# A change to a kernel

A Trainium2 kernel in raw Bass. Each change is traced through the code before it is run; then its result is given, and at the end why.

## The inputs

The reference program's inputs, by name, type and shape:

~~~text
x: float32 [4, 512, 128]
ctx_1024: float32 [4, 32, 128]
L0_attn_gate_w: float32 [128, 1, 7]
L0_attn_gate_b: float32 [128]
L0_attn_cand_w: float32 [128, 1, 7]
L0_attn_cand_b: float32 [128]
L0_attn_log_decay: float32 [128]
L0_attn_out_w: float32 [128, 128]
L0_attn_out_b: float32 [128]
L0_attn_norm_w: float32 [128]
L0_xattn_ln1_g: float32 [128]
L0_xattn_ln1_b: float32 [128]
L0_xattn_ln2_g: float32 [128]
L0_xattn_ln2_b: float32 [128]
L0_xattn_Wq: float32 [128, 1024]
L0_xattn_Wkv: float32 [128, 2048]
L0_xattn_Wo: float32 [1024, 128]
L0_ffn_Wq: float32 [128, 128]
L0_ffn_bq: float32 [128]
L0_ffn_Wk: float32 [128, 128]
L0_ffn_bk: float32 [128]
L0_ffn_Wv: float32 [128, 128]
L0_ffn_bv: float32 [128]
L0_ffn_Wo: float32 [128, 128]
L0_ffn_bo: float32 [128]
L0_ffn_router_w: float32 [128, 1]
L0_ffn_router_b: float32 [1]
L0_ffn_W1: float32 [4, 128, 512]
L0_ffn_b1: float32 [4, 512]
L0_ffn_W2: float32 [4, 512, 128]
L0_ffn_b2: float32 [4, 128]
L0_ffn_ln1_g: float32 [128]
L0_ffn_ln1_b: float32 [128]
L0_ffn_ln2_g: float32 [128]
L0_ffn_ln2_b: float32 [128]
L1_attn_norm1_w: float32 [128]
L1_attn_norm2_w: float32 [128]
L1_attn_conv_w: float32 [128, 4]
L1_attn_conv_b: float32 [128]
L1_attn_wq: float32 [128, 128]
L1_attn_wk: float32 [128, 128]
L1_attn_wv: float32 [128, 128]
L1_attn_wb: float32 [128, 16]
L1_attn_wa: float32 [128, 16]
L1_attn_wo: float32 [128, 128]
L1_attn_wg: float32 [128, 345]
L1_attn_wu: float32 [128, 345]
L1_attn_wd: float32 [345, 128]
L1_xattn_Wq: float32 [128, 128]
L1_xattn_bq: float32 [128]
L1_xattn_Wk: float32 [128, 128]
L1_xattn_bk: float32 [128]
L1_xattn_Wv: float32 [128, 128]
L1_xattn_bv: float32 [128]
L1_xattn_Wo: float32 [128, 128]
L1_xattn_bo: float32 [128]
L1_ffn_ln1_w: float32 [128]
L1_ffn_ln2_w: float32 [128]
L1_ffn_wqkv: float32 [192, 128]
L1_ffn_wo: float32 [128, 128]
L1_ffn_gate_w: float32 [8, 128]
L1_ffn_w13: float32 [8, 512, 128]
L1_ffn_w2: float32 [8, 128, 256]
~~~

## The kernel

This version passes the check below. Parts that the changes do not touch are left out, as marked.

~~~python
from contextlib import ExitStack
import numpy as np
import concourse.bass as bass
from concourse import mybir
ALU = mybir.AluOpType
ACT = mybir.ActivationFunctionType
AX = mybir.AxisListType
F32 = mybir.dt.float32
I32 = mybir.dt.int32
BF16 = mybir.dt.bfloat16
B, T, D = 4, 512, 128
H, HD = 16, 8
# ... lines 13 to 25 left out
CB = 16
# ... lines 27 to 33 left out
for _n, _w in (("gate_w", 7), ("cand_w", 7), ("gate_b", 1), ("cand_b", 1), ("log_decay", 1), ("out_b", 1),
               ("norm_w", 1), ("x_ln1_g", 1), ("x_ln1_b", 1), ("x_ln2_g", 1), ("x_ln2_b", 1), ("f_bq", 1),
               ("f_bk", 1), ("f_bo", 1), ("router_b", 1), ("f_b1", 16), ("f_b2", 4), ("f_ln1_g", 1),
               ("f_ln1_b", 1), ("f_ln2_g", 1), ("f_ln2_b", 1), ("norm1_w", 1), ("norm2_w", 1), ("conv_w", 4),
               ("conv_b", 1), ("c_bq", 1), ("c_bk", 1), ("c_bv", 1), ("c_bo", 1), ("m_ln1_w", 1), ("m_ln2_w", 1),
               ("eps_attn", 1), ("eps5", 1), ("eps6", 1), ("four", 1), ("head_mask", 16), ("tie_rank", 32)):
# ... lines 40 to 46 stand in the diff
    "wD": (("g_wq", 128), ("g_wk", 128), ("g_wv", 128), ("g_wb", 128), ("g_wa", 128), ("pick_k", 256), ("pick_v", 128),
           ("head_one", 128), ("head_pick", 32), ("o_s", 2048), ("wg", FI),
# ... lines 49 to 54 left out
def program(nc, xT, ctxT, vecs, groups, out, stages=6):
    ctx = ExitStack()
    with ctx:
# ... lines 58 to 60 left out
        def sem(name):
            if name not in sem_of:
                sem_of[name] = ctx.enter_context(nc.semaphore(name))
            return sem_of[name]
        vec = sb("vec", NVEC)
        x_cur = sb("x_cur", B * T).rearrange("p (b t) -> p b t", b=B)
        x_aux = sb("x_aux", B * T).rearrange("p (b t) -> p b t", b=B)
        cent = sb("cent", B * T).rearrange("p (b t) -> p b t", b=B)
        dev = sb("dev", B * T).rearrange("p (b t) -> p b t", b=B)
        ctx_in = sb("ctx_in", B * S)
        ctx_ln = sb("ctx_ln", B * S)
        stat = sb("stat", 64)
        width = {g: sum(w for _, w in cols) for g, cols in GROUPS.items()}
# ... lines 74 to 79 stand in the diff
        for g, cols in GROUPS.items():
            at = 0
            for n, w in cols:
                wt[n] = place[g][:, at:at + w]
# ... lines 84 to 87 left out
        ps = ctx.enter_context(nc.psum_tensor("ps", [128, 8, 512], F32))
        def v(name, i=0, n=1):
            c = VEC[name][0] + i
            return vec[:, c:c + n]
        class Carve:
            def __init__(self):
                self.at = 0
# ... lines 95 to 97 left out
                assert self.at <= arena_cols, self.at
                return a
# ... lines 100 to 196 stand in the diff
            ins.then_inc(sem("dve_link"), 1)
            e.wait_ge(sem("dve_link"), link_count[0])
        def load_first(e):
            for g in ("wB", "wC", "wM0", "wE", "wF"):
                e.dma_start(place[g][:, 0:width[g]], groups[g]).then_inc(sem("load_" + g), 16)
# ... lines 202 to 207 left out
        y1 = cv(B * T).rearrange("p (b t) -> p b t", b=B)
        decay = stat[:, 63:64]
        diag = cv(TAPS * D).rearrange("p (k n) -> p k n", k=TAPS)
        PB = B - 1
# ... lines 212 to 217 stand in the diff
        sp_steps += [load_x, load_first]
        n_ctx = make_norm([(ctx_in[:, :], ctx_ln[:, :], B * S, 3)], [(sem("load_ctx"), 16)], gain="x_ln1_g",
                          bias="x_ln1_b", other_table=True)
        def b1_dve(e):
            e.memset(x_pad[:, :, 0:P], 0.0)
            e.memset(x_pad[:, :, P + T:], 0.0).then_inc(sem("b1_pad"), 1)
            e.wait_ge(sem("b1_pad"), 1)
            e.wait_ge(sem("load_vec"), 16)
            e.wait_ge(sem("load_xpad"), 16)
            for n, (acc, w, b0) in enumerate(((cand, "cand_w", 0), (gate, "gate_w", PB))):
                for k in range(TAPS):
                    src = x_pad[:, b0:, k:k + T]
                    if k == 0:
                        e.tensor_scalar(acc[:, b0:, :], src, v(w, k), None, ALU.mult).then_inc(sem(f"tap{n}"), 1)
                    else:
# ... lines 233 to 239 stand in the diff
                link(e, e.tensor_tensor(gate[:, b, :], gate[:, b, :], cand[:, b, :], ALU.mult))
                e.wait_ge(sem("b1_decay"), 1)
                e.tensor_tensor_scan(hid[:, b, :], decay.to_broadcast([128, T]), gate[:, b, :], 0.0, ALU.mult,
                                     ALU.add).then_inc(sem("b1_scan"), 1)
            for b in range(B):
# ... lines 245 to 251 stand in the diff
            e.activation(decay, v("log_decay"), ACT.Exp).then_inc(sem("b1_decay"), 1)
            for b in range(B):
                if b < PB:
                    e.wait_ge(sem("b1_gate"), b + 1)
                    e.activation(gate[:, b, :], ps[:, 4 + b, :], ACT.Sigmoid, bias=v("gate_b"))
                else:
                    e.wait_ge(sem("tap1"), TAPS)
# ... lines 259 to 272 stand in the diff
                for k in range(TAPS):
                    if b == 0:
                        e.wait_ge(sem("b1_diag"), k + 1)
# ... lines 276 to 282 stand in the diff
                    e.wait_ge(sem("norm_cent"), 1)
                e.matmul(ps[:, b, :], wt["out_w"], hid[:, b, :], start=True, stop=True).then_inc(sem("b1_proj"), 1)
        pool_steps.append(b1_pool)
# ... lines 286 to 307 stand in the diff
            x_pt = c(4 * 4 * T).rearrange("p (s k q) -> p s k q", s=4, k=4)
            x_ptc = c(2 * T).rearrange("p (s q) -> p s q", s=2)
# ... lines 310 to 359 left out
            def b2_pe(e):
# ... lines 361 to 363 left out
                def proj(what, n):
                    b, hp = divmod(n, 8)
                    e.wait_ge(*n_lat.done(b))
# ... lines 367 to 385 left out
                def transposes(P):
# ... lines 387 to 397 left out
                    e.transpose(ps[0:2 * S, 6, q * 128:q * 128 + 128], x_prob[:, P % 3, T:T + 2 * S],
                                ident).then_inc(sem("ctx_turned"), 1)
# ... lines 400 to 426 left out
                e.wait_ge(*n_ctx.done(0))
# ... lines 428 to 439 left out
                e.wait_ge(*n_lat.done(0))
# ... lines 441 to 480 left out
            def b2_act(e):
# ... lines 482 to 487 left out
                def exp(P, r):
# ... lines 489 to 492 left out
                    e.activation(prob_of(P, r).rearrange("p (a k) -> p a k", a=2), score_banks(r), ACT.Exp,
                                 bias=x_neg[:, at_:at_ + 1], accum_out=x_sums[:, at_:at_ + 1]).then_inc(sem("exp_done"), 1)
# ... lines 495 to 501 left out
                e.wait_ge(*b1_done)
# ... lines 503 to 521 left out
            def b2_dve(e):
                e.wait_ge(*b1_done)
# ... lines 524 to 557 left out
                def total(b):
                    e.wait_ge(sem("b2_out"), b + 1)
                    e.tensor_tensor(x_aux[:, b, :], ps[:, 7, :], x_cur[:, b, :], ALU.add).then_inc(sem("bank7_read"), 1)
# ... lines 561 to 582 left out
            def b2_pool(e):
                e.wait_ge(*b1_done)
# ... lines 585 to 594 left out
            pe_steps.append(b2_pe)
            act_steps.append(b2_act)
# ... lines 597 to 603 stand in the diff
            SC = HD ** -0.5
# ... lines 605 to 611 left out
            packs = [[c(H * T // 2).bitcast(BF16).rearrange("p (h t) -> p h t", h=H) for _ in range(2)]
                     for _ in range(2)]
# ... lines 614 to 628 left out
            (score, max_done, score2, exp_done, m_split, m_rows, part_done, written, b7_read, split_q, split_k,
             parts_out) = (
                sem(f"{tag}_{x}") for x in ("score", "max", "score2", "exp", "m_split", "m_rows", "part", "written",
# ... lines 632 to 656 left out
            def pe(e):
# ... lines 658 to 681 left out
                def out(b):
                    e.wait_ge(ot_done, batches_0 + b + 1)
                    e.wait_ge(b7_read, at7["out", b, 0] - 1)
                    e.matmul(ps[:, 7, :], wt[wo], ot, start=True, stop=True).then_inc(written, 1)
# ... lines 686 to 747 left out
            def act(e):
                e.wait_ge(parts_out, 16 * 8)
                for hg in range(4):
                    pack(e, 0, 1, hg)
                for step in range(STEPS):
                    G, u = step // 16, step % 16
                    if u == 7 and 1 <= G <= NG:
                        e.wait_ge(m_turned, groups_0 + G)
                        if G >= 3:
                            e.wait_ge(m_rows, 16 * (G - 2))
                        e.copy(m_sb[:, (G - 1) % 2, :], ps[0:12, 6, :]).then_inc(m_copied, 1)
                    if u == 8 and 1 <= G <= NG:
                        e.wait_ge(m_copied, groups_0 + G)
                        if G >= 2:
                            e.wait_ge(m_rows, 16 * (G - 1))
                        e.dma_start(q_pack[(G - 1) // 4 % 2][ROWS:ROWS + 3, group_w(G - 1), :],
                                    m_sb[:, (G - 1) % 2, :]).then_inc(m_rows, 16)
                    m = step - LAG
                    if 0 <= m < 16 * NG:
                        e.wait_ge(score2, m + 1)
                        if m >= 8:
                            e.wait_ge(part_done, (m - 8) // 4 + 1)
                        q0 = u // 4 * 128 if causal else 0
                        e.activation(p_t[:, m % 8, q0:T], ps[:, S1 + m % S2, q0:T], ACT.Exp).then_inc(exp_done, 1)
# ... lines 772 to 790 left out
            def dve(e):
                def qk(b, j):
# ... lines 793 to 797 left out
                    if rope:
# ... lines 799 to 801 left out
                        if j % 2:
                            e.wait_ge(b7_read, at7["qk", b, j])
                            e.tensor_tensor(dev[:, j - 1, :], dev[:, j - 1, :], dev[:, j, :],
                                            ALU.add).then_inc(qk_ready, 1)
# ... lines 806 to 829 left out
                for step in range(STEPS):
# ... lines 831 to 856 left out
                    if G % 4 == 1 and G // 4 < B and u == 0:
# ... lines 858 to 864 left out
                        if bias_v:
                            bias = wt[bias_v].rearrange("p (h d) -> p h d", h=H).unsqueeze(1).to_broadcast(
                                [128, 4, H, HD])
                            e.tensor_tensor(out_v, in_v, bias, ALU.add).then_inc(b7_read, 1)
# ... lines 869 to 872 left out
            def pool(e):
# ... lines 874 to 879 left out
                def split_max(G):
# ... lines 881 to 887 left out
                    e.tensor_tensor(m_rest, m_t, pad[:, 0], ALU.subtract).then_inc(m_split, 1)
# ... lines 889 to 891 left out
                    e.tensor_tensor(pad[:, 2], m_rest, pad[:, 1], ALU.subtract).then_inc(m_split, 1)
# ... lines 893 to 911 left out
            def sp(e):
                for b in range(B):
                    for i, ready in ((0, 1), (1, 3), (2, 4)):
                        for w in range(2):
                            e.wait_ge((split_q, split_k)[w], 4 * b + ready)
# ... lines 917 to 932 left out
            pe_steps.append(pe)
            act_steps.append(act)
            dve_steps.append(dve)
# ... lines 936 to 938 left out
        if stages >= 3:
# ... lines 940 to 946 stand in the diff
            key, key_f, key_c = c(T), c(T), c(T)
            key_i = c(T).bitcast(I32)
            W1, W2 = wt["W1"], wt["W2"]
            NI = E0 * C0
            def moe_pe(e):
                e.wait_ge(sem("load_wM0"), 16)
                def route(b):
                    e.wait_ge(*n3.done(b))
                    if b == 0:
                        e.wait_ge(*n3.done(3))
# ... lines 957 to 960 left out
                def down(b, i):
                    e.wait_ge(sem("relu_gated"), b * NI + i + 1)
                    if i == 0 and b >= 2:
                        e.wait_ge(sem("b3_sum"), b - 1)
# ... lines 965 to 979 left out
            def moe_act(e):
                for n in range(B * NI):
# ... lines 982 to 984 left out
                    e.activation(act_r[:, n % 4, :], ps[:, n % 4, :], ACT.Relu,
                                 bias=v("f_b1", n % NI)).then_inc(sem("relu_done"), 1)
# ... lines 987 to 993 left out
            def moe_dve(e):
# ... lines 995 to 1011 left out
                def total(b):
# ... lines 1013 to 1020 left out
                    i.then_inc(sem("b3_sum"), 1)
# ... lines 1022 to 1029 left out
            def moe_sp(e):
                e.wait_ge(sem("b2_out"), B)
                e.dma_start(reg1[:, 0:width["wD"]], groups["wD"]).then_inc(sem("load_wD"), 16)
# ... lines 1033 to 1037 left out
                e.dma_start(reg2[:, 0:width["wM1"]], groups["wM1"]).then_inc(sem("load_wM1"), 16)
            pe_steps.append(moe_pe)
            act_steps.append(moe_act)
# ... lines 1041 to 1052 stand in the diff
            s_in = sem(tag + "_gated") if weight else s_prod
            extra = extra or {}
            R = rows
            def pe(e):
                if load:
                    e.wait_ge(sem("load_" + load), 16)
                e.wait_ge(*src_done[B - 1])
                for step in extra.get("pe_first", ()):
                    step(e)
                for b in range(B):
                    for i in range(per + 2):
                        n = b * per + i
                        if i < per:
                            if n >= 2:
                                e.wait_ge(s_silu, n - 1)
                                e.wait_ge(s_prod, n - 1)
                            e.matmul(ps[0:R, n % 2, :], w_gate(i), src[:, b, :], start=True, stop=True)
                            e.matmul(ps[0:R, 2 + n % 2, :], w_up(i), src[:, b, :], start=True,
                                     stop=True).then_inc(s_up, 1)
                        if i >= 2:
                            m = n - 2
                            e.wait_ge(s_in, m + 1)
                            if i == 2 and b >= 2:
                                e.wait_ge(sem(tag + "_sum"), b - 1)
                            e.matmul(ps[:, 4 + b % 2, :], w_down(i - 2), act_r[0:R, m % 4, :], start=(i == 2),
                                     stop=(i == per + 1)).then_inc(s_down, 1)
                        if "pe" in extra:
                            extra["pe"](e, b, i)
            def act(e):
                for step in extra.get("act_first", ()):
                    step(e)
                for n in range(B * per):
                    e.wait_ge(s_up, n + 1)
                    if n >= 4:
                        e.wait_ge(s_down, n - 3)
                    e.activation(act_r[0:R, n % 4, :], ps[0:R, n % 2, :], ACT.Silu).then_inc(s_silu, 1)
                    if "act" in extra:
                        extra["act"](e, n // per, n % per)
            def dve(e):
                for step in extra.get("dve_first", ()):
                    step(e)
                for b in range(B):
                    for i in range(per):
                        n = b * per + i
                        e.wait_ge(s_silu, n + 1)
                        e.tensor_tensor(act_r[0:R, n % 4, :], act_r[0:R, n % 4, :], ps[0:R, 2 + n % 2, :],
                                        ALU.mult).then_inc(s_prod, 1)
                        if "dve" in extra:
                            extra["dve"](e, b, i)
                    e.wait_ge(s_down, (b + 1) * per)
                    extra["total"](e, b).then_inc(sem(tag + "_sum"), 1)
# ... lines 1104 to 1117 left out
        if stages >= 4:
# ... lines 1119 to 1140 left out
            g_w, g_u, g_ke = (reg2[:, a * B * T:(a + 1) * B * T] for a in range(3))
            g_gamma, g_gq = o_all, dev.rearrange("p b t -> p (b t)")
            g_pq = (xa_flat, o_all[:, 0:3 * M], hist_flat[:, BL * M:BL * M + 2 * M], o_all[:, 3 * M:4 * M])
            OC = CB * BL * 32
            prod_o = [reg2[:, a * OC:(a + 1) * OC] for a in range(2)]
            neg_delta = reg2[:, T * HD:T * (HD + 4)].rearrange("p (n i j) -> p n i j", i=BL, j=4)
            o_tok = o_all.rearrange("p (t j) -> p t j", j=4)
            PADW = CTAPS - 1
# ... lines 1149 to 1156 stand in the diff
            PICKS = 33
            READY = {x: n_ + 1 for n_, x in enumerate(("gamma", "ke", "gq", "w", "u", "q0", "q1", "q2", "q3"))}
# ... lines 1159 to 1164 left out
            def b4_pe(e):
                e.wait_ge(sem("load_wD"), 16)
                e.wait_ge(sem("b4_xc"), 1)
                def proj(w, bank, b):
                    e.matmul(ps[:, bank, :], wt[w], x_aux[:, b, :], start=True, stop=True).then_inc(sem("b4_proj"), 1)
# ... lines 1170 to 1227 left out
            def b4_act(e):
                e.wait_ge(sem("b4_conv"), CTAPS)
                e.activation(x_aux[:, :, :], x_aux[:, :, :], ACT.Silu, bias=v("conv_b")).then_inc(sem("b4_xc"), 1)
                e.wait_ge(sem("b4_proj"), B)
                e.activation(split_i(g_alpha), tokens_by_i(ps[:, 0:B, :]), ACT.Sigmoid,
                             bias=v("four")).then_inc(sem("b4_act_read"), 1)
# ... lines 1234 to 1236 left out
                for n_, (sq, r, first) in enumerate(((k_sq, r_k, 2 * B), (q_sq, r_q, 4 * B))):
                    for b in range(B):
                        e.wait_ge(sem("b4_proj"), first + b + 1)
                        e.activation(sq[:, b * T:b * T + T], ps[:, b, :], ACT.Square).then_inc(sem("b4_square"), 1)
                    for b in range(B):
                        x, done = r[:, b * T:b * T + T], n_ * B + b + 1
                        e.wait_ge(sem("b4_sum"), done)
                        e.activation(x, ps[:, 4 + b, :], ACT.Ln, bias=v("eps6")).then_inc(sem("b4_ln"), 1)
                        e.wait_ge(sem("b4_ln"), done)
                        e.activation(x, x, ACT.Exp, scale=-0.5).then_inc(sem("b4_rlen"), 1)
# ... lines 1247 to 1265 left out
                for n_ in range(NB):
                    for a, js in enumerate(halves):
                        if n_:
                            e.wait_ge(state[a], n_)
                        e.activation(rank1[:, n_ % 2, js, :, BL], hist[:, n_, js, :], ACT.Copy,
                                     scale=gamma[:, n_:n_ + 1]).then_inc(carry[a], 1)
                    if n_ < PICKS - QK:
                        picked(QK + n_)
            def b4_dve(e):
                link(e, e.memset(xp[:, :, 0:PADW], 0.0))
                for b in range(B):
                    e.wait_ge(*n4.done(b))
# ... lines 1278 to 1324 left out
                for x in (g_w, g_u):
                    x_ = by_i(x)
                    for i in range(1, BL):
                        for s_ in range(1, i + 1):
# ... lines 1329 to 1332 left out
                            if i == s_ == BL - 1:
                                o.then_inc(sem("b4_ready"), 1)
                                e.wait_ge(sem("b4_ready"), READY["w" if x is g_w else "u"])
# ... lines 1336 to 1350 left out
                for n_ in range(NB):
# ... lines 1352 to 1356 left out
                    slot = n_ % (2 * CB)
# ... lines 1358 to 1364 left out
                    for a, js in enumerate(halves):
                        e.wait_ge(scan[a], 3 * n_ + 1)
                        e.tensor_reduce(neg_delta[:, n_, :, js], terms[:, slot, :, js, :], AX.X,
                                        ALU.add).then_inc(scan[a], 1)
# ... lines 1369 to 1375 left out
                    for a, js in enumerate(halves):
                        e.wait_ge(scan[a], 3 * n_ + 3)
                        e.wait_ge(carry[a], n_ + 1)
                        e.tensor_reduce(hist[:, n_ + 1, js, :], rank1[:, n_ % 2, js, :, :], AX.X,
                                        ALU.add).then_inc(state[a], 1)
                e.wait_ge(sem("b4_out"), OUT_OPS * (NCB - 2))
                outputs(e, NCB - 1, sem("b4_last_out"), 0)
                for b in range(B):
                    e.wait_ge(sem("b4_mix"), b + 1)
                    e.tensor_tensor(x_aux[:, b, :], ps[:, b, :], x_cur[:, b, :], ALU.add).then_inc(sem("b4_h"), 1)
# ... lines 1386 to 1430 left out
            def b4_pe2(e):
                e.wait_ge(sem("b4_ready"), READY["u"])
                for ch in range(NCB):
# ... lines 1434 to 1438 left out
                    for b in range(B):
                        for j in range(4):
                            i = e.matmul(ps[:, b, cols_], wt["o_s"][:, (b * 4 + j) * 128:(b * 4 + j + 1) * 128],
# ... lines 1442 to 1444 left out
            pe_steps += [b4_pe, b4_pe2]
            act_steps.append(b4_act)
            dve_steps.append(b4_dve)
            pool_steps.append(b4_pool)
            c = Carve()
            hn = c(B * T).rearrange("p (b t) -> p b t", b=B)
# ... lines 1451 to 1457 stand in the diff
            gated("b4f", FC, FW, hn, [n.done(b) for b in range(B)],
# ... lines 1459 to 1465 stand in the diff
            qc = c(B * T).rearrange("p (b t) -> p b t", b=B)
# ... lines 1467 to 1473 left out
            fin5 = final
            N5 = B * QB
            def b5_pe(e):
                e.wait_ge(sem("load_wE"), 16)
                e.wait_ge(*fin5.done(B - 1))
                e.wait_ge(sem("load_ctx"), 16)
                e.matmul(ps[:, 4, 0:B * S], wt["c_Wk"], ctx_in[:, :], start=True, stop=True).then_inc(sem("b5_proj"), 1)
# ... lines 1481 to 1485 left out
                for b in range(B):
                    e.matmul(ps[:, b, :], wt["c_Wq"], x_cur[:, b, :], start=True, stop=True).then_inc(sem("b5_proj"), 1)
# ... lines 1488 to 1523 left out
            def b5_act(e):
                for b in range(B):
                    e.wait_ge(sem("b5_proj"), 3 + b)
                    e.activation(qc[:, b, :], ps[:, b, :], ACT.Identity, bias=v("c_bq")).then_inc(sem("b5_exp"), 1)
                for n_ in range(N5 + 3):
                    if n_ < N5:
                        e.wait_ge(sem("b5_shift"), n_ + 1)
                        e.activation(pc[:, n_ % 4, :, :], pc[:, n_ % 4, :, :], ACT.Exp).then_inc(sem("b5_exp"), 1)
# ... lines 1532 to 1539 left out
            def b5_dve(e):
# ... lines 1541 to 1551 left out
                def heads(b):
# ... lines 1553 to 1555 left out
                    e.tensor_scalar(oc[:, b % 2, :], ps[:, 4 + b % 2, :], v("c_bv"), None,
                                    ALU.add).then_inc(sem("b5_heads"), 1)
                def total(b):
                    e.wait_ge(sem("b5_out"), b + 1)
                    e.scalar_tensor_tensor(out=x_aux[:, b, :], in0=ps[:, 6 + b % 2, :], scalar=v("c_bo"),
                                           in1=x_cur[:, b, :], op0=ALU.add, op1=ALU.add).then_inc(sem("b5_sum"), 1)
                hs = lambda x: x.unsqueeze(2).to_broadcast([128, H, S])
                for n_ in range(N5 + 8):
                    if n_ < N5:
# ... lines 1565 to 1570 left out
                        e.tensor_tensor(pc[:, a, :, :], score, hs(st5[:, 0, a, :]),
                                        ALU.subtract).then_inc(sem("b5_shift"), 1)
# ... lines 1573 to 1589 left out
            pe_steps.append(b5_pe)
# ... lines 1591 to 1607 stand in the diff
            w_T = c(T // 2).bitcast(BF16)
            sel_bf = c(E1 * 64).bitcast(BF16)
            w_mid, w_rest = (c(QB * E1).rearrange("p (q e) -> p q e", q=QB) for _ in range(2))
            w_part = c(3 * QB * E1 // 2).bitcast(BF16).rearrange("p (i q e) -> p i q e", i=3, q=QB)
            r8 = [c(QB * E1).rearrange("p (q e) -> p q e", q=QB) for _ in range(6)]
            r1 = [c(QB) for _ in range(8)]
# ... lines 1614 to 1633 left out
            def r_exp(e, b):
                e.wait_ge(sem("r_shift"), b + 1)
                e.activation(r8[0], r8[0], ACT.Exp).then_inc(sem("r_exp"), 1)
# ... lines 1637 to 1642 left out
            def top2_a(e, b):
# ... lines 1644 to 1648 left out
                e.tensor_tensor(pr, lg, bc(r1[0]), ALU.subtract).then_inc(sem("r_shift"), 1)
# ... lines 1650 to 1719 left out
            def first_act(e):
# ... lines 1721 to 1727 left out
            w13, w2 = wt["w13"], wt["w2"]
# ... lines 1729 to 1732 left out
            gated("b6f", E1 * C1, 128, hn6, [n7.done(b) for b in range(B)], lambda i: w13_of(i, 0),
                  lambda i: w13_of(i, 1), lambda i: w2[:, i * 128:(i + 1) * 128], act6, load="wM1",
                  weight=lambda b, i: wide_w[:, b % 2, i // C1, :], weight_ready=lambda b: (sem("r_wide"), E1 * (b + 1)),
# ... lines 1736 to 1742 stand in the diff
                e.wait_ge(*final.done(b))
                e.dma_start(out[:, b, :], x_cur[:, b, :]).then_inc(sem("stored"), 16)
# ... lines 1745 to 1748 left out
        def _(eng):
# ... lines 1750 to 1752 left out
        def _(eng):
# ... lines 1754 to 1756 left out
        def _(eng):
# ... lines 1758 to 1760 left out
        def _(eng):
# ... lines 1762 to 1764 left out
        def _(eng):
# ... lines 1766 to 1775 left out
def layouts(i):
    f = np.float32
    one = lambda a: np.asarray(a).reshape(-1, 1)
    vec = {
# ... lines 1780 to 1797 left out
        "tie_rank": np.tile(np.arange(E1, 0, -1).astype(f), (128, 4)),
    }
    for n, (_, w) in VEC.items():
# ... lines 1801 to 1819 left out
    wd = np.zeros((128, 3, 128), f)
    wd[:FW] = tr(i["L1_attn_wd"].reshape(3, FW, 128), (1, 0, 2))
    vm = (np.arange(128)[:, None, None] // 32 + 4 * np.arange(4)[None, :, None]
          == np.arange(128)[None, None, :] // 8).astype(f).reshape(128, 512)
    causal = np.where(np.arange(128)[None, :] > np.arange(128)[:, None], f(NEG), f(0))
    sel = np.zeros((128, 8, 128), f)
    for ex in range(8):
# ... lines 1827 to 1832 stand in the diff
        "f_bv": np.repeat(i["L0_ffn_bv"].reshape(1, 128), 128, 0),
        "f_Wo": group_rows(i["L0_ffn_Wo"]), "router": np.repeat(i["L0_ffn_router_w"], 128, 1),
# ... lines 1835 to 1837 left out
        "g_wb": np.repeat(i["L1_attn_wb"], HD, 1), "g_wa": np.repeat(i["L1_attn_wa"], HD, 1),
# ... lines 1839 to 1866 left out
~~~

## The check

Each version is built for the chip and then run in the instruction-level simulator with its race detector on. The run must end, and the outputs must be finite and agree with the reference within bounds. A version can fail by a data race, a semaphore race, a deadlock, NaN or inf, wrong values, a read of memory that it has not written, or a refusal by the build. The simulator fills memory that was never written with NaN and refuses most reads of bytes that still belong to an earlier tile. The race detector takes semaphore waits and drains, with what follows from them, as order. Queue order serves between TensorE's matmuls and transposes, except in the row-tile case below; on another engine it does not order a compute instruction's write after an earlier compute instruction's read, whatever the distance. It also counts as data races, when nothing orders them, two engines on one PSUM bank and 32-partition quadrant, reads included; two matmuls from different row tiles of one tiling mode into one bank and quadrant; and two Pool instructions in which different Q7 cores both read or both write the same 16 partitions, the cores being counted from each operand's start partition. A wait on an engine's compute instruction covers its earlier compute instructions. Most reads of SBUF or PSUM bytes last written under another tensor's name are refused, padding included.

## Change 1, to the kernel above

~~~diff
--- before.py
+++ after.py
@@ -40,7 +40,8 @@
     VEC[_n] = (sum(w for _, w in VEC.values()), _w)
 NVEC = sum(w for _, w in VEC.values())
 GROUPS = {
-    "wA": (("out_w", 128), ("ident", 128), ("ones", 128)),
+    "wA": (("ident", 128), ("ones", 128), ("centre", 128)),
+    "wO": (("out_w", 128),),
     "wB": (("Wq", 1024), ("Wkv", 2048), ("Wo", 1024)),
     "wC": (("f_Wq", 128), ("f_Wk", 128), ("f_Wv", 128), ("f_bv", 128), ("f_Wo", 128), ("router", 128)),
     "wM0": (("W1", 2048), ("W2", 2048)),
@@ -74,6 +75,7 @@
         reg1 = sb("reg1", max(width["wB"], width["wD"]))
         reg2 = sb("reg2", max(width["wM0"], width["wM1"]))
         place = {"wB": reg1, "wD": reg1, "wM0": reg2, "wM1": reg2}
+        place["wO"] = reg2[:, width["wM0"]:width["wM0"] + width["wO"]]
         for g in ("wA", "wC", "wE", "wF"):
             place[g] = sb(g + "_sb", width[g])
         wt = {}
@@ -100,97 +102,125 @@
         ident, ones = wt["ident"], wt["ones"]
         class Norm:
             count = 0
-            def __init__(self, chunks, ready, gain=None, bias=None, eps="eps5", mean=True,
-                         other_table=False):
-                self.other_table = other_table
+            def __init__(self, chunks, ready, gain=None, bias=None, eps="eps5", mean=True, other_table=False,
+                         plus=None, held=False):
+                self.other_table, self.plus, self.held = other_table, plus, held
                 self.chunks, self.ready, self.gain, self.bias, self.eps, self.mean = chunks, ready, gain, bias, eps, mean
                 self.first = Norm.count
                 Norm.count += len(chunks)
             def tmp(self, buf, n):
                 _, _, w, slot = self.chunks[n]
                 return buf[:, slot, 0:w]
-            def pe(self, e):
-                def mean(n):
-                    src, _, w, slot = self.chunks[n]
+            def centred(self, n):
+                src, _, w, slot = self.chunks[n]
+                return src if not self.mean else self.tmp(cent, n) if self.held else ps[:, slot, 0:w]
+            def pe_centre(self, e, n):
+                src, _, w, slot = self.chunks[n]
+                e.wait_ge(*self.ready[n])
+                if self.before:
+                    e.wait_ge(sem("norm_done"), self.before)
+                e.matmul(ps[:, slot, 0:w], wt["centre"], src, start=True, stop=True).then_inc(sem("norm_mean"), 1)
+            def pe_var(self, e, n):
+                _, _, w, slot = self.chunks[n]
+                if not self.mean and self.before:
+                    e.wait_ge(sem("norm_done"), self.before)
+                e.wait_ge(sem("norm_sq"), self.first + n + 1)
+                e.matmul(ps[:, 4 + slot, 0:w], ones, self.tmp(dev, n), start=True, stop=True).then_inc(sem("norm_var"), 1)
+            def act(self, e, n):
+                _, _, w, slot = self.chunks[n]
+                e.wait_ge(sem("norm_var"), self.first + n + 1)
+                e.activation(self.tmp(dev, n), ps[:, 4 + slot, 0:w], ACT.Ln, bias=v(self.eps)).then_inc(sem("norm_ln"), 1)
+                e.wait_ge(sem("norm_ln"), self.first + n + 1)
+                e.activation(self.tmp(dev, n), self.tmp(dev, n), ACT.Exp, scale=-0.5).then_inc(sem("norm_dev"), 1)
+            def dve_squares(self, e, n):
+                c = self.centred(n)
+                if self.mean:
+                    e.wait_ge(sem("norm_mean"), self.first_mean + n + 1)
+                else:
                     e.wait_ge(*self.ready[n])
-                    if self.first >= 1:
-                        e.wait_ge(sem("norm_done"), self.first)
-                    e.matmul(ps[:, slot, 0:w], ones, src, start=True, stop=True).then_inc(sem("norm_mean"), 1)
-                def var(n):
-                    src, _, w, slot = self.chunks[n]
-                    if not self.mean and self.first >= 1:
-                        e.wait_ge(sem("norm_done"), self.first)
-                    e.wait_ge(sem("norm_sq"), self.first + n + 1)
-                    e.matmul(ps[:, 4 + slot, 0:w], ones, self.tmp(dev, n), start=True,
-                             stop=True).then_inc(sem("norm_var"), 1)
-                N = len(self.chunks)
-                for n in range(N + 2):
-                    if self.mean and n < N:
-                        mean(n)
-                    if n >= 2:
-                        var(n - 2)
-            def act(self, e):
-                if self.other_table:
-                    e.preload_act_table_set("natural_log_exp_and_others")
-                for n, (src, _, w, slot) in enumerate(self.chunks):
-                    e.wait_ge(sem("norm_var"), self.first + n + 1)
-                    e.activation(self.tmp(dev, n), ps[:, 4 + slot, 0:w], ACT.Ln,
-                                 bias=v(self.eps)).then_inc(sem("norm_ln"), 1)
-                    e.wait_ge(sem("norm_ln"), self.first + n + 1)
-                    e.activation(self.tmp(dev, n), self.tmp(dev, n), ACT.Exp, scale=-0.5).then_inc(sem("norm_dev"), 1)
-            def dve(self, e):
-                self.dve_squares(e)
-                self.dve_scale(e)
-            def dve_squares(self, e):
-                for n, (src, dst, w, slot) in enumerate(self.chunks):
-                    c = src
-                    if self.mean:
-                        c = self.tmp(cent, n)
-                        e.wait_ge(sem("norm_mean"), self.first_mean + n + 1)
-                        e.tensor_tensor(c, src, ps[:, slot, 0:w], ALU.subtract).then_inc(sem("norm_cent"), 1)
-                        e.wait_ge(sem("norm_cent"), self.first_mean + n + 1)
+                if self.held:
+                    _, _, w, slot = self.chunks[n]
+                    e.tensor_copy(c, ps[:, slot, 0:w]).then_inc(sem("norm_held"), 1)
+                    e.wait_ge(sem("norm_held"), n + 1)
+                if self.before:
+                    e.wait_ge(sem("norm_done"), self.before)
+                e.tensor_tensor(self.tmp(dev, n), c, c, ALU.mult).then_inc(sem("norm_sq"), 1)
+            def dve_scale(self, e, n):
+                dst, c = self.chunks[n][1], self.centred(n)
+                e.wait_ge(sem("norm_dev"), self.first + n + 1)
+                if self.gain is None:
+                    e.tensor_tensor(dst, c, self.tmp(dev, n), ALU.mult).then_inc(sem("norm_done"), 1)
+                elif self.bias is None:
+                    last = dst if self.plus is None else self.tmp(cent, n)
+                    o = e.scalar_tensor_tensor(out=last, in0=c, scalar=v(self.gain), in1=self.tmp(dev, n), op0=ALU.mult,
+                                               op1=ALU.mult)
+                    if self.plus is not None:
+                        o.then_inc(sem("norm_scaled"), 1)
+                        e.wait_ge(sem("norm_scaled"), self.scaled + n + 1)
+                        o = e.tensor_tensor(dst, self.tmp(cent, n), self.plus[:, n, :], ALU.add)
+                    o.then_inc(sem("norm_done"), 1)
+                else:
+                    e.scalar_tensor_tensor(out=self.tmp(cent, n), in0=c, scalar=v(self.gain), in1=self.tmp(dev, n),
+                                           op0=ALU.mult, op1=ALU.mult).then_inc(sem("norm_scaled"), 1)
+                    e.wait_ge(sem("norm_scaled"), self.scaled + n + 1)
+                    if self.plus is None:
+                        o = e.tensor_scalar(dst, self.tmp(cent, n), v(self.bias), None, ALU.add)
                     else:
-                        e.wait_ge(*self.ready[n])
-                    if self.first:
-                        e.wait_ge(sem("norm_done"), self.first)
-                    e.tensor_tensor(self.tmp(dev, n), c, c, ALU.mult).then_inc(sem("norm_sq"), 1)
-            def dve_scale(self, e):
-                for n, (src, dst, w, slot) in enumerate(self.chunks):
-                    c = self.tmp(cent, n) if self.mean else src
-                    e.wait_ge(sem("norm_dev"), self.first + n + 1)
-                    if self.gain is None:
-                        e.tensor_tensor(dst, c, self.tmp(dev, n), ALU.mult).then_inc(sem("norm_done"), 1)
-                    elif self.bias is None:
-                        e.scalar_tensor_tensor(out=dst, in0=c, scalar=v(self.gain), in1=self.tmp(dev, n),
-                                               op0=ALU.mult, op1=ALU.mult).then_inc(sem("norm_done"), 1)
-                    else:
-                        e.scalar_tensor_tensor(out=self.tmp(cent, n), in0=c, scalar=v(self.gain),
-                                               in1=self.tmp(dev, n), op0=ALU.mult,
-                                               op1=ALU.mult).then_inc(sem("norm_scaled"), 1)
-                        e.wait_ge(sem("norm_scaled"), self.scaled + n + 1)
-                        e.tensor_scalar(dst, self.tmp(cent, n), v(self.bias), None,
-                                        ALU.add).then_inc(sem("norm_done"), 1)
+                        o = e.scalar_tensor_tensor(out=dst, in0=self.tmp(cent, n), scalar=v(self.bias),
+                                                   in1=self.plus[:, n, :], op0=ALU.add, op1=ALU.add)
+                    o.then_inc(sem("norm_done"), 1)
             def done(self, n):
                 return sem("norm_done"), self.first + n + 1
         mean_count, scaled_count = [0], [0]
         def make_norm(*a, **k):
             n = Norm(*a, **k)
-            n.first_mean, n.scaled = mean_count[0], scaled_count[0]
+            n.first_mean, n.scaled, n.before = mean_count[0], scaled_count[0], n.first
             if n.mean:
                 mean_count[0] += len(n.chunks)
-            if n.bias is not None:
+            if n.bias is not None or n.plus is not None:
                 scaled_count[0] += len(n.chunks)
             return n
+        def norm_pe(items):
+            def f(e):
+                N = len(items)
+                for t in range(N + 2):
+                    if t == B and t < N:
+                        items[t - 2][0].pe_var(e, items[t - 2][1])
+                    if t < N and items[t][0].mean:
+                        items[t][0].pe_centre(e, items[t][1])
+                    u = t - 2 if t < B or N <= B else t - 1
+                    if 0 <= u < N:
+                        items[u][0].pe_var(e, items[u][1])
+            return f
+        def norm_act(items):
+            def f(e):
+                for n, b in items:
+                    if n.other_table and b == 0:
+                        e.preload_act_table_set("natural_log_exp_and_others")
+                    n.act(e, b)
+            return f
+        def norm_dve(items):
+            def f(e):
+                lag = B if len(items) <= B else 2
+                for t in range(len(items) + lag):
+                    if t < len(items):
+                        items[t][0].dve_squares(e, items[t][1])
+                    if t >= lag:
+                        items[t - lag][0].dve_scale(e, items[t - lag][1])
+            return f
+        def add_norms(*norms):
+            items = [(n, b) for n in norms for b in range(len(n.chunks))]
+            for n in norms[1:]:
+                n.before = norms[0].first
+            pe_steps.append(norm_pe(items))
+            act_steps.append(norm_act(items))
+            dve_steps.append(norm_dve(items))
         def batches(src, dst):
             return [(src[:, b, :], dst[:, b, :], T, b) for b in range(B)]
         def counted(name, base=0, step=1):
             return [(sem(name), base + step * (b + 1)) for b in range(B)]
         pe_steps, act_steps, dve_steps, pool_steps, sp_steps = [], [], [], [], []
         final = None
-        def add_norm(n):
-            pe_steps.append(n.pe)
-            act_steps.append(n.act)
-            dve_steps.append(n.dve)
         link_count = [0]
         def link(e, ins):
             link_count[0] += 1
@@ -212,12 +242,13 @@
         def load_x(e):
             e.dma_start(vec[:, :], vecs).then_inc(sem("load_vec"), 16)
             e.dma_start(place["wA"][:, :], groups["wA"]).then_inc(sem("load_wA"), 16)
+            e.dma_start(place["wO"], groups["wO"]).then_inc(sem("load_wA"), 16)
             e.dma_start(x_pad[:, :, P:P + T], xT).then_inc(sem("load_xpad"), 16)
             e.dma_start(x_cur[:, :, :], xT).then_inc(sem("load_x"), 16)
             e.dma_start(ctx_in[:, :], ctxT).then_inc(sem("load_ctx"), 16)
         sp_steps += [load_x, load_first]
         n_ctx = make_norm([(ctx_in[:, :], ctx_ln[:, :], B * S, 3)], [(sem("load_ctx"), 16)], gain="x_ln1_g",
-                          bias="x_ln1_b", other_table=True)
+                          bias="x_ln1_b", other_table=True, held=True)
         def b1_dve(e):
             e.memset(x_pad[:, :, 0:P], 0.0)
             e.memset(x_pad[:, :, P + T:], 0.0).then_inc(sem("b1_pad"), 1)
@@ -233,7 +264,7 @@
                         e.wait_ge(sem(f"tap{n}"), k)
                         e.scalar_tensor_tensor(out=acc[:, b0:, :], in0=src, scalar=v(w, k), in1=acc[:, b0:, :],
                                                op0=ALU.mult, op1=ALU.add).then_inc(sem(f"tap{n}"), 1)
-            n_ctx.dve_squares(e)
+            n_ctx.dve_squares(e, 0)
             e.wait_ge(sem("load_x"), 16)
             for b in range(B):
                 e.wait_ge(sem("b1_cand"), b + 1)
@@ -245,7 +276,7 @@
                 e.wait_ge(sem("b1_proj"), b + 1)
                 e.scalar_tensor_tensor(out=y1[:, b, :], in0=ps[:, b, :], scalar=v("out_b"), in1=x_cur[:, b, :],
                                        op0=ALU.add, op1=ALU.add).then_inc(sem("b1_y"), 1)
-            n_ctx.dve_scale(e)
+            n_ctx.dve_scale(e, 0)
             link(e, e.tensor_copy(wt_bf[:, 0:128], ident))
         def b1_act(e):
             e.wait_ge(sem("load_vec"), 16)
@@ -259,14 +290,14 @@
                     e.activation(gate[:, b, :], gate[:, b, :], ACT.Sigmoid, bias=v("gate_b"))
                 e.wait_ge(sem("tap0"), TAPS)
                 e.activation(cand[:, b, :], cand[:, b, :], ACT.Tanh, bias=v("cand_b")).then_inc(sem("b1_cand"), 1)
-            n_ctx.act(e)
+            norm_act([(n_ctx, 0)])(e)
         def b1_pool(e):
             e.wait_ge(sem("load_vec"), 16)
-            e.wait_ge(sem("load_wA"), 16)
+            e.wait_ge(sem("load_wA"), 32)
             for k in range(TAPS):
                 e.tensor_scalar(diag[:, k, :], ident, v("gate_w", k), 1.0, ALU.mult, ALU.mult).then_inc(sem("b1_diag"), 1)
         def b1_pe(e):
-            e.wait_ge(sem("load_wA"), 16)
+            e.wait_ge(sem("load_wA"), 32)
             e.wait_ge(sem("load_xpad"), 16)
             e.wait_ge(sem("b1_pad"), 1)
             for b in range(PB):
@@ -276,7 +307,7 @@
                     i = e.matmul(ps[:, 4 + b, :], diag[:, k, :], x_pad[:, b, k:k + T], start=(k == 0),
                                  stop=(k == TAPS - 1))
                 i.then_inc(sem("b1_gate"), 1)
-            n_ctx.pe(e)
+            norm_pe([(n_ctx, 0)])(e)
             for b in range(B):
                 e.wait_ge(sem("b1_scan"), b + 1)
                 if b == B - 1:
@@ -286,22 +317,12 @@
         pe_steps.append(b1_pe)
         act_steps.append(b1_act)
         dve_steps.append(b1_dve)
-        n = make_norm(batches(y1, x_aux), counted("b1_y"), gain="norm_w", eps="eps_attn", mean=False)
-        add_norm(n)
-        def residual(name, k, prev):
-            def f(e):
-                for b in range(B):
-                    e.wait_ge(*prev.done(b))
-                    e.tensor_tensor(x_aux[:, b, :], x_aux[:, b, :], x_cur[:, b, :], ALU.add).then_inc(sem(name), 1)
-            return f
-        dve_steps.append(residual("b1_sum", 0, n))
-        n = make_norm(batches(x_aux, x_cur), counted("b1_sum"))
-        add_norm(n)
-        final = n
+        n1 = make_norm(batches(y1, x_aux), counted("b1_y"), gain="norm_w", eps="eps_attn", mean=False, plus=x_cur)
+        n2 = make_norm(batches(x_aux, x_cur), [n1.done(b) for b in range(B)])
+        n_lat = make_norm(batches(x_cur, x_aux), [n2.done(b) for b in range(B)], gain="x_ln2_g", bias="x_ln2_b")
+        add_norms(n1, n2, n_lat)
         if stages >= 2:
-            b1_done = final.done(B - 1)
-            n_lat = make_norm(batches(x_cur, x_aux), [final.done(b) for b in range(B)], gain="x_ln2_g", bias="x_ln2_b")
-            add_norm(n_lat)
+            b1_done = n2.done(B - 1)
             Wq, Wkv, Wo = wt["Wq"], wt["Wkv"], wt["Wo"]
             XP, XPAIRS, XHALF = B * 8, B * 32, KEYS // 2
             c = Carve()
@@ -597,7 +618,7 @@
             dve_steps.append(b2_dve)
             pool_steps.append(b2_pool)
             n = make_norm(batches(x_aux, x_cur), [(sem("bank7_read"), at7["out", b]) for b in range(B)])
-            add_norm(n)
+            add_norms(n)
             final = n
         def narrow(nth, src, src_ready, dst, tag, load, wq, wk, wv, wo, bias_v=None, rope=None):
             causal = rope is not None
@@ -940,7 +961,7 @@
             b3_res = narrow(0, x_cur, [final.done(b) for b in range(B)], x_aux, "b3", "wC", "f_Wq", "f_Wk", "f_Wv", "f_Wo",
                             bias_v="f_bv")
             n3 = make_norm(batches(x_aux, x_aux), b3_res, gain="f_ln1_g", bias="f_ln1_b")
-            add_norm(n3)
+            add_norms(n3)
             c = Carve()
             mask = c(2 * 4 * T).rearrange("p (a e t) -> p a e t", a=2, e=4)
             act_r = c(4 * T).rearrange("p (s t) -> p s t", s=4)
@@ -1041,12 +1062,8 @@
             pool_steps.append(moe_pool)
             dve_steps.append(moe_dve)
             sp_steps.append(moe_sp)
-            n = make_norm(batches(x_aux, x_aux), counted("b3_sum"), gain="f_ln2_g", bias="f_ln2_b")
-            add_norm(n)
-            dve_steps.append(residual("b3_both", 0, n))
-            n = make_norm(batches(x_aux, x_cur), counted("b3_both"))
-            add_norm(n)
-            final = n
+            n_moe = make_norm(batches(x_aux, x_aux), counted("b3_sum"), gain="f_ln2_g", bias="f_ln2_b", plus=x_cur)
+            n_ffn = make_norm(batches(x_aux, x_cur), [n_moe.done(b) for b in range(B)])
         def gated(tag, per, rows, src, src_done, w_gate, w_up, w_down, act_r, weight=None, load=None, weight_ready=None,
                   extra=None):
             s_up, s_silu, s_prod, s_down = (sem(f"{tag}_{x}") for x in ("up", "silu", "prod", "down"))
@@ -1149,8 +1166,8 @@
             halves = (slice(0, 2), slice(2, 4))
             scan, state, carry = ([sem(f"b4_{x}{a}") for a in range(2)] for x in ("scan", "state", "carry"))
             n = make_norm([(x_cur[:, b, :], xp[:, b, PADW:], T, b) for b in range(B)],
-                          [final.done(b) for b in range(B)], gain="norm1_w", eps="eps6", mean=False)
-            add_norm(n)
+                          [n_ffn.done(b) for b in range(B)], gain="norm1_w", eps="eps6", mean=False)
+            add_norms(n_moe, n_ffn, n)
             n4 = n
             PAIR0 = (None, 0, 3, 5)
             GAMMA, KE, WW, UU, QK, GQ = 0, 1, 9, 17, 21, 25
@@ -1451,7 +1468,7 @@
             act4 = c(4 * T).rearrange("p (s t) -> p s t", s=4)
             n = make_norm([(x_aux[:, b, :], hn[:, b, :], T, b) for b in range(B)], counted("b4_h"), gain="norm2_w",
                           eps="eps6", mean=False)
-            add_norm(n)
+            add_norms(n)
             def b4_total(e, b):
                 link(e, e.tensor_tensor(x_aux[:, b, :], ps[:, 4 + b % 2, :], x_aux[:, b, :], ALU.add))
                 return e.tensor_tensor(x_aux[:, b, :], x_aux[:, b, :], x_cur[:, b, :], ALU.add)
@@ -1459,7 +1476,7 @@
                   lambda i: wt["wg"][:, i * FW:(i + 1) * FW], lambda i: wt["wu"][:, i * FW:(i + 1) * FW],
                   lambda i: wt["wd"][0:FW, i * 128:(i + 1) * 128], act4, extra={"total": b4_total})
             n = make_norm(batches(x_aux, x_cur), counted("b4f_sum"), other_table=True)
-            add_norm(n)
+            add_norms(n)
             final = n
         if stages >= 5:
             c = Carve()
@@ -1591,17 +1608,16 @@
             act_steps.append(b5_act)
             dve_steps.append(b5_dve)
             n = make_norm(batches(x_aux, x_cur), counted("b5_sum"))
-            add_norm(n)
             final = n
         if stages >= 6:
             n6 = make_norm(batches(x_cur, x_aux), [final.done(b) for b in range(B)], gain="m_ln1_w", mean=False)
-            add_norm(n6)
+            add_norms(n, n6)
             b6_res = narrow(1, x_aux, [n6.done(b) for b in range(B)], x_aux, "b6", "wF", "m_q", "m_k", "m_v", "m_wo",
                             rope=("m_qr", "m_kr"))
             c = Carve()
             hn6 = c(B * T).rearrange("p (b t) -> p b t", b=B)
             n7 = make_norm(batches(x_aux, hn6), b6_res, gain="m_ln2_w", mean=False)
-            add_norm(n7)
+            add_norms(n7)
             wide_w = c(2 * E1 * T).rearrange("p (a e t) -> p a e t", a=2, e=E1)
             act6 = c(4 * T).rearrange("p (s t) -> p s t", s=4)
             w_pad = c(QB * 128).rearrange("p (q n) -> p q n", q=QB)
@@ -1736,7 +1752,7 @@
                   extra={"pe": pe_extra, "act": act_extra, "dve": dve_extra, "total": b6_total,
                          "pe_first": [first_pe], "act_first": [first_act], "dve_first": [first_dve]})
             n = make_norm(batches(x_aux, x_cur), counted("b6f_sum"), other_table=True)
-            add_norm(n)
+            add_norms(n)
             final = n
         def store(e):
             for b in range(B):
@@ -1827,6 +1843,7 @@
         sel[ex:24:8, ex] = 1.0
     mats = {
         "out_w": tr(i["L0_attn_out_w"]), "ident": np.eye(128, dtype=f), "ones": np.full((128, 128), 1.0 / D, f),
+        "centre": np.eye(128, dtype=f) - f(1.0 / D),
         "Wq": i["L0_xattn_Wq"], "Wkv": i["L0_xattn_Wkv"],
         "Wo": tr(i["L0_xattn_Wo"].reshape(8, 128, 128), (1, 0, 2)).reshape(128, 1024),
         "f_Wq": by_dim(i["L0_ffn_Wq"], 1), "f_Wk": by_dim(i["L0_ffn_Wk"], 1), "f_Wv": i["L0_ffn_Wv"],
~~~

### Trace

1. Hunks in order.
- GROUPS: `wA` becomes ident, ones, centre (384 columns); `out_w` moves to the new group `wO`.
- `place["wO"]`: columns of `reg2` after `width["wM0"]` = 4096, so 4096 to 4224.
- Norm: per-item methods; the mean comes from a matmul with `centre`, read from PSUM banks 0-3; new `plus`, `held`, `before`; semaphore `norm_held` appears and every `norm_cent` increment goes.
- `norm_pe`, `norm_act`, `norm_dve`, `add_norms`: several norms interleaved in one step per engine.
- `load_x`: a second DMA on `load_wA`; the shown waits become 32.
- `n_ctx`: `held=True`; b1_dve, b1_act and b1_pe call the per-item forms.
- n1, n2, n_lat merged; both `residual` steps replaced by `plus`; n_moe, n_ffn and norm1 merged; b5's norm merged with n6; the rest use `add_norms`.
- mats: a `centre` matrix, eye minus 1/D.

2. Does `wO` fit and get written under the right name? `reg2` is as wide as the larger of wM0 and wM1. The passing kernel already slices `reg2[:, a * B * T:(a + 1) * B * T]` for a up to 2, which needs 6144 columns. Columns 4096 to 4224 fit. `load_x` writes them before use, and `load_first` writes `reg2[:, 0:4096]` for wM0, which is disjoint. `out_w` is read only by b1's projection in the printed code; wM1 is loaded by moe_sp after `wait_ge(sem("b2_out"), B)`.

3. Is the doubled `load_wA` a semaphore race? Two DMAs add 16 each, and b1_pool and b1_pe wait for 32, the full sum. Only the full count is awaited, so the partial increments cannot satisfy it early. Closed for the printed waits.

4. Is the centre matrix right? The matmul computes lhsT.T @ rhs; eye minus 1/128 is symmetric, so ps = x - mean(x). Operands are [128,128] and [128,w]; one bank holds 512 fp32. Legal.

5. n_ctx, which runs inside b1. PE: `norm_pe([(n_ctx, 0)])` has N = 1. At t=0 it runs `pe_centre` into bank 3 with `norm_mean` to 1; at t=1, u=-1; at t=2, u=0 gives `pe_var` into bank 7. DVE: `dve_squares(e, 0)` waits `norm_mean` 1, copies bank 3 to `cent` with `.then_inc(sem("norm_held"), 1)`, waits `norm_held` 1, squares into `dev` and raises `norm_sq` to 1. ACT then does Ln and Exp. So `held` frees bank 3 for `ps[:, b, :]` with b=3 in the projection.

6. Which wait guards that reuse of bank 3? The b1_pe hunk is `@@ -276,7`, covering old lines 276 to 282, and ends with `if b == B - 1:`. The next line is printed in the listing and lies outside every hunk: `e.wait_ge(sem("norm_cent"), 1)`. It therefore stays in the new version.

7. Who increments `norm_cent` now? The old increment was `e.tensor_tensor(c, src, ps[:, slot, 0:w], ALU.subtract).then_inc(sem("norm_cent"), 1)`, deleted with the old `dve_squares`. The new `dve_squares` and `dve_scale` increment `norm_held`, `norm_sq`, `norm_scaled` and `norm_done`. No added or other printed line increments `norm_cent`. `sem(name)` creates a semaphore on demand, so the name raises no error; it simply stays at 0. An increment in a left-out line cannot be excluded, but none of the printed producers supplies it.

8. By hand: b=0,1,2 on PE wait `b1_scan` 1,2,3, run their matmuls and raise `b1_proj` to 3. At b=3, `b1_scan` reaches 4, then PE waits `norm_cent` >= 1 with the value 0. The fourth projection is never issued. DVE does y1 for b=0..2, then waits `b1_proj` 4 and stops there, before `n_ctx.dve_scale(e, 0)`. `norm_done` stays 0, so PE, ACT and SP work that waits on it cannot proceed. No path raises `norm_cent`, so this holds on every schedule.

9. The merged pipeline beyond it. Three norms give N = 12. PE: t=2 and 3 do var of n1,0 and n1,1; t=4 does var n1,2, then centre n2,0, then var n1,3; t=5 does centre n2,1 and var n2,0; the last, t=12, does u=11. DVE at lag 2: t=2 scales n1,0; t=4 squares n2,0, whose centre needs `n1.done(0)`, raised at t=2; t=8 squares n_lat,0, needing `n2.done(0)`, raised at t=6. `norm_done` increments follow item order, so `first + n + 1` matches. No cycle here.

10. Does rewriting `dev` slot 0 at t=4 race with the scale of n1,0? That scaling chain ends in `norm_done`, PE waits for it before centre n2,0, and DVE waits for the resulting `norm_mean`. Ordered through semaphores. The same chain covers `x_cur` overwritten by n2 and `x_aux` overwritten by n_lat. `scaled` values: n_ctx 0, n1 1, n_lat 5, matching the increments.

11. Are the operands of the non-held squares legal? For n2, `centred` returns `ps[:, slot, 0:w]`, and `e.tensor_tensor(self.tmp(dev, n), c, c, ALU.mult)` then takes two PSUM inputs. The Trainium skill's page "PSUM — Partial Sum Buffer" says a VectorE instruction may take at most one tensor input from PSUM, and that trn2 reads the second as zeros without an error. The variance would become 0 and the scale 1/sqrt(eps): wrong values, if reached. Whether the builder refuses it is not stated. The `dve_scale` forms have PSUM in0 and SBUF `dev` in1, which is legal.

12. Remaining hunks. n_moe with bias and plus counts `scaled` once and raises `norm_scaled` once per item. b5's norm with n6 has N = 8, so PE and DVE follow the same schedule. In `norm_act` the preload sits at b == 0 of its norm only. These add nothing earlier than step 8.

13. Weighing: the orphaned wait on `norm_cent` stops PE in the first stage on every schedule. The double PSUM read lies behind it at run time and would matter first only if the build rejects it, which the skill's "no error" wording makes less likely. The forecast is a deadlock, with PE at `e.wait_ge(sem("norm_cent"), 1)` and DVE at `b1_proj` 4.

Verdict before the run: it deadlocks (chance of passing: 2 in 100).

### Result

The version was refused by the build.

~~~text
AssertionError: tensor_tensor: in0 and in1 cannot both be in PSUM; an instruction reads at most one non-scalar input from PSUM (copy one to SBUF first)
  line 1776, in program: @block.vector
  line 1779, in _: step(eng)
  line 207, in f: items[t][0].dve_squares(e, items[t][1])
  line 147, in dve_squares: e.tensor_tensor(self.tmp(dev, n), c, c, ALU.mult).then_inc(sem("norm_sq"), 1)
~~~

## Trying a fix

Step 11 found this: `dve_squares` passes `c` as in0 and in1, both PSUM for a norm with `mean=True` unless held. Copying every centred chunk to `cent` cures it and frees banks 0-3 before scaling. Counting copies as `norm_cent`, from `first_mean`, also closes step 8's wait.

~~~diff
--- before.py
+++ after.py
@@ -104,5 +104,5 @@
             count = 0
             def __init__(self, chunks, ready, gain=None, bias=None, eps="eps5", mean=True, other_table=False,
-                         plus=None, held=False):
+                         plus=None, held=True):
                 self.other_table, self.plus, self.held = other_table, plus, held
                 self.chunks, self.ready, self.gain, self.bias, self.eps, self.mean = chunks, ready, gain, bias, eps, mean
@@ -139,8 +139,8 @@
                 else:
                     e.wait_ge(*self.ready[n])
-                if self.held:
+                if self.mean and self.held:
                     _, _, w, slot = self.chunks[n]
-                    e.tensor_copy(c, ps[:, slot, 0:w]).then_inc(sem("norm_held"), 1)
-                    e.wait_ge(sem("norm_held"), n + 1)
+                    e.tensor_copy(c, ps[:, slot, 0:w]).then_inc(sem("norm_cent"), 1)
+                    e.wait_ge(sem("norm_cent"), self.first_mean + n + 1)
                 if self.before:
                     e.wait_ge(sem("norm_done"), self.before)
~~~

Squares and scales then read SBUF, and the first `norm_cent` increment, from `n_ctx`, releases the fourth projection. Each `cent` slot is rewritten only after the previous norm's `done` reaches PE and returns through `norm_mean`. Banks 0-3 are free once the last `norm_sq` arrives, as before the change. The centre matmul and merged norms stay. The remaining risk is a left-out user of `load_wA` or of `reg2` columns 4096 to 4224, or a race in the merged order. Chance of passing: 85 in 100.

The patched version passed the check.

The run confirms that the two edits together cure the fault for the check; neither was tested alone, and the patched version was not run on a chip. The patch gives up reading the centred values straight from PSUM: every norm with `mean=True` again spends a VectorE instruction filling `cent`. The centre matmul, `plus` and the merged norms stay. `held=True` in the call for `n_ctx` is now redundant. The sentence on `cent` slots before the run holds only for norms with `mean=True`: `n1` has `mean=False` and first writes `cent` when it scales, and its write to slot 3 is ordered after `n_ctx` by VectorE's own wait on `norm_done` for `self.before`, not through `norm_mean`.

## Why change 1 failed

A VectorE instruction may take at most one tensor input from PSUM, as the Trainium skill's page "PSUM — Partial Sum Buffer" states, and one slice given twice counts as two. The build enforces this while it emits the instruction, before any engine runs. Before the change the subtraction read one PSUM operand and wrote `cent`, so the square took both inputs from SBUF.

The second fault has its own rule: a wait needs a producer that still increments its semaphore. The old subtraction was that producer for the wait left in b1_pe.

On a chip. The build refuses this version, so no program exists and nothing reaches a chip.

The trace in hindsight. Step 11 found the pair and quoted the line, but let it go with "Whether the builder refuses it is not stated". Step 13 then took the page's "no error", which describes the chip, as a sign that the build would accept it, and ranked a run-time deadlock first. The instruction is emitted on every build before any engine runs, so the illegal pair should have ranked above a wait in the run; the check itself lists a refusal by the build.

Steps 6 to 8 describe a second fault that the printed code supports, the wait on `norm_cent` without an increment. No run showed it: the build refused the first version, and the patched version has the increment again.

Step 8's "this holds on every schedule" presumes a program that the build never produced. Step 4's legality check covered only the matmul.

To carry over. When a change makes an operand come from PSUM instead of SBUF, check each VectorE instruction that takes it for a second PSUM tensor input, the same slice given twice included. Rank a pair that breaks this rule ahead of any run-time hang, because the build refuses it before anything runs.
